# A change to a kernel

A Trainium2 kernel in raw Bass. Each change is traced through the code before it is run; then its result is given, and at the end why.

## The inputs

The reference program's inputs, by name, type and shape:

~~~text
x: float32 [100000, 32]
src: int32 [50000]
dst: int32 [50000]
edge_attr_16: float32 [50000, 16]
edge_weight: float32 [50000]
L1_gnn_w: float32 [4, 32, 32]
L1_gnn_fc_w: float32 [1, 64]
L1_gnn_fc_b: float32 [1]
L1_gnn_bias: float32 [32]
L2_gnn_W1: float32 [80, 56]
L2_gnn_b1: float32 [56]
L2_gnn_W2: float32 [56, 32]
L2_gnn_b2: float32 [32]
~~~

## The kernel

This version passes the check below. Parts that the changes do not touch are left out, as marked.

~~~python
from contextlib import ExitStack
import numpy as np
import concourse.bass as bass
from concourse import mybir
ALU = mybir.AluOpType
ACT = mybir.ActivationFunctionType
AX = mybir.AxisListType
F32 = mybir.dt.float32
F16 = mybir.dt.float16
I32 = mybir.dt.int32
P = 128
N = 100000
E = 50000
F = 32
H = 4
A = 16
MID = 56
C = 14
T = 392
CHUNKS = T // C
TURNS = CHUNKS // 2
EP = P * T
ROWS = 784
NP = P * ROWS
NC = ROWS // CHUNKS
LOW = 256
HIGH = 391
PADKEY = (HIGH - 1) * LOW + LOW - 1
RW = 36
WS, WD = 3, 2 + A
CAT = 2 * F + A + 1
BIG = 1.5e38
SKIP = 200000.0
assert T % (2 * C) == 0 and EP >= E and NP >= N and PADKEY >= N and (2 * C) % 4 == 0
def build_gnn(nc, x, src, dst, attr, ew, w, fc_w, fc_b, bias, W1, b1, W2, b2, out):
    mid_table = [nc.dram_tensor(f"mid_table{k}", (EP, W), F32).ap() for k, W in enumerate((WS, WD))]
    edge_table = [nc.dram_tensor(f"edge_table{k}", (EP, W), F32).ap() for k, W in enumerate((WS, WD))]
# ... lines 38 to 41 left out
    with ExitStack() as ctx:
        def sb(name, shape, dt=F32):
            return ctx.enter_context(nc.sbuf_tensor(name, shape, dt))
        def sem(name):
            return ctx.enter_context(nc.semaphore(name))
        def sems(name, n=2):
            return [sem(f"{name}{i}") for i in range(n)]
        digits_row = sb("digits_row", [P, T], F16)
        before = sb("before", [P, P], F16)
        rest = sb("rest", [P, P], F16)
        ones16 = sb("ones16", [P, P], F16)
        first_row = sb("first_row", [P, P])
        ident = sb("ident", [P, P])
        onesT = sb("onesT", [P, T])
# ... lines 56 to 61 left out
        X = sb("X", [P, T, F])
        SEG = sb("SEG", [P, T + 1, F])
        PAY = [SEG[:, :, :].rearrange("p t f -> p (t f)")[:, 0:T * W].rearrange("p (t w) -> p t w", w=W)
               for W in (WS, WD)]
# ... lines 66 to 71 stand in the diff
        whole = [sb(f"whole{k}", [P, T]) for k in range(2)]
        last = [sb(f"last{k}", [P, T]) for k in range(2)]
        deg = [sb(f"deg{k}", [P, T]) for k in range(2)]
        more = sb("more", [P, T])
        tail = sb("tail", [P, T])
        src_row = [sb(f"src_row{k}", [P, T], I32) for k in range(2)]
        dst_row = [sb(f"dst_row{k}", [P, T], I32) for k in range(2)]
        out_row = [sb(f"out_row{k}", [P, T], I32) for k in range(2)]
        a_src = sb("a_src", [P, H, T])
        a_dst = sb("a_dst", [P, H, T])
        seg_flat = SEG[:, :, :].rearrange("p t f -> p (t f)")
# ... lines 83 to 89 stand in the diff
        rank_c = sb("rank_c", [P, C])
        int_c = sb("int_c", [P, 2, C], I32)
        flt_c = sb("flt_c", [P, 2, C])
        row_c = [sb(f"row_c{b}", [P, 2, C], I32) for b in range(2)]
        got = [sb(f"got{b}", [P, 2, C * RW]) for b in range(2)]
        put = [sb(f"put{b}", [P, C * RW]) for b in range(2)]
        attr_c = [sb(f"attr_c{b}", [P, C, WD]) for b in range(2)]
        sums = sb("sums", [P, NC])
# ... lines 98 to 103 stand in the diff
        a_dst_flat = a_dst[:, :, :].rearrange("p h t -> p (h t)")
        a_src_flat = a_src[:, :, :].rearrange("p h t -> p (h t)")
        cat = a_dst_flat[:, 0:C * CAT].rearrange("p (c k) -> p c k", k=CAT)
# ... lines 107 to 112 stand in the diff
            .rearrange("p (c h f) -> p c h f", h=H, f=F)
        node_out = [sb(f"node_out{b}", [P, NC, F]) for b in range(2)]
        w_all = X[:, 0:P, :]
# ... lines 116 to 121 stand in the diff
        endsT = sb("endsT", [F, 2, P])
        carryT = sb("carryT", [F, P + 1])
        carry = sb("carry", [P, F])
        hist_ps = ctx.enter_context(nc.psum_tensor("hist_ps", [P, 512], F32))
        count_ps = [ctx.enter_context(nc.psum_tensor(f"count_ps{b}", [P, 512], F32)) for b in range(2)]
# ... lines 127 to 132 stand in the diff
        consts_iota, consts_load, consts_dve = sem("consts_iota"), sem("consts_load"), sem("consts_dve")
        edges_in = sem("edges_in")
        attr_copied = sem("attr_copied")
        hist_hot, hist_free, hist_done, base_ready = sem("hist_hot"), sem("hist_free"), sem("hist_done"), sem("base_ready")
        rank_hot, rank_free, rank_ready, rank_read, rank_done = (
# ... lines 138 to 143 stand in the diff
        var_ready, std_ready = sem("var_ready"), sem("std_ready")
        got_free = sems("got_free")
        gathers = {n: sems(f"gather_{n}_") for n in ("l0", "l1", "l2", "l3")}
        scatters = {n: sems(f"scatter_{n}_") for n in ("l0", "l1", "l2", "l3")}
        put_ready = sems("put_ready")
        layer_done = sem("layer_done")
        layer_start = sem("layer_start")
        init_in, init_out, init_padded = sems("init_in"), sems("init_out"), sems("init_padded")
        tables_ready = sem("tables_ready")
        h1_ready, h1_stored, h1_loaded, h1_used = sems("h1_ready"), sems("h1_stored"), sems("h1_loaded"), sems("h1_used")
        h1_all = sem("h1_all")
        e_ready, p_ready = sem("e_ready"), sem("p_ready")
        q_ready, q_free, y_ready, y_used = sem("q_ready"), sem("q_free"), sem("y_ready"), sem("y_used")
        turned, copied = sem("turned"), sem("copied")
        attr_loaded, attr_used = sems("attr_loaded"), sems("attr_used")
        cat_ready, cat_used, hid_ready, hid_copied, hid_act, v_ready = (
            sem("cat_ready"), sem("cat_used"), sem("hid_ready"), sem("hid_copied"), sem("hid_act"), sem("v_ready"))
        node_loaded, node_used, node_ready, node_stored = (
            sems("node_loaded"), sems("node_used"), sems("node_ready"), sems("node_stored"))
        nodes_done = sem("nodes_done")
        staging_set = sem("staging_set")
        PRIMED = [s for pair in (*sort_scatter, *scatters.values()) for s in pair]
        PRIME = 16
        primer_row = bias.rearrange("(a n) -> a n", a=1)
        def take(eng, s, n=1):
            eng.wait_ge(s, n)
            eng.sem_inc(s, -n)
# ... lines 171 to 176 stand in the diff
        def _(pool):
            nc.gpsimd.iota(digits_row[:, :], [[1, T]], base=0, channel_multiplier=0,
# ... lines 179 to 184 left out
            pool.drain().then_inc(consts_iota, 1)
            pool.wait_ge(consts_iota, 1)
            nc.gpsimd.affine_select(out=ident[:, :], in_=ident[:, :], compare_op=ALU.not_equal, fill=1.0,
                                    base=0, pattern=[[-1, P]], channel_multiplier=1).then_inc(consts_iota, 1)
            nc.gpsimd.affine_select(out=before[:, :], in_=before[:, :], compare_op=ALU.is_ge, fill=0.0,
                                    base=-1, pattern=[[1, P]], channel_multiplier=-1).then_inc(consts_iota, 1)
            nc.gpsimd.affine_select(out=rest[:, :], in_=rest[:, :], compare_op=ALU.is_ge, fill=0.0,
# ... lines 192 to 198 stand in the diff
                for j in range(C):
                    pool.indirect_dma_start(
                        got[b][:, way, j * width:(j + 1) * width], None, table,
                        bass.IndirectOffsetOnAxis(ap=row_c[b][:, way, j:j + 1], axis=0),
                        bounds_check=N - 1, oob_is_err=False).then_inc(s, 16)
            def scatter(b, table, data, width, s, bound):
                for j in range(C):
                    pool.indirect_dma_start(
# ... lines 207 to 213 stand in the diff
                            take(pool, rows_ready[b])
                            take(pool, pay_ready[b])
                            scatter(b, (mid_table, edge_table)[n][k],
                                    put[b][:, :], W,
                                    sort_scatter[2 * k + n][b], EP - 1)
# ... lines 219 to 224 stand in the diff
                name = f"l{layer}"
                with pool.Fori(0, TURNS) as i:
# ... lines 227 to 234 left out
                with pool.Fori(0, TURNS) as i:
# ... lines 236 to 241 stand in the diff
        @block.sync
        def _(sp):
# ... lines 244 to 249 stand in the diff
            sp.dma_start(fcw_sb[:, :], fc_w.to_broadcast([P, 2 * F])).then_inc(consts_load, 16)
# ... lines 251 to 256 left out
            sp.dma_start(W2_sb[MID:MID + 1, :], b2.rearrange("(a n) -> a n", a=1)).then_inc(consts_load, 16)
# ... lines 258 to 292 stand in the diff
                    take(sp, h1_ready[b])
                    sp.dma_start(h1v[:, i * 2 + b, :], put[b][:, 0:C * F]).then_inc(h1_stored[b], 16)
            for b in range(2):
                take(sp, h1_used[b], 1)
            with sp.Fori(0, TURNS) as i:
                for b in range(2):
                    take(sp, h1_used[b])
                    sp.dma_start(got[b][:, 0, 0:C * F], h1v[:, i * 2 + b, :]).then_inc(h1_loaded[b], 16)
            av = edge_table[1].rearrange("(p t) w -> p t w", t=T)
            sp.wait_ge(layer_done, 2)
            with sp.Fori(0, TURNS) as i:
                for b in range(2):
                    c = i * 2 + b
                    take(sp, attr_used[b])
                    sp.dma_start(attr_c[b][:, :, :], av[:, bass.ts(c, C), :]).then_inc(attr_loaded[b], 16)
                    take(sp, node_used[b])
                    sp.dma_start(node_in[b][:, :, :], x2v[:, bass.ts(c, NC), :]).then_inc(node_loaded[b], 16)
# ... lines 310 to 329 stand in the diff
                        for b in range(2):
# ... lines 331 to 336 stand in the diff
                    nc.scalar.activation(std[:, 0:n], var[:, 0:n], ACT.Sqrt).then_inc(std_ready, 1)
            with act.Fori(0, TURNS) as i:
# ... lines 339 to 341 left out
            with act.Fori(0, TURNS) as i:
# ... lines 343 to 353 stand in the diff
            with act.Fori(0, TURNS) as i:
                for b in range(2):
# ... lines 356 to 358 left out
                    for g, (j0, j1) in enumerate(GROUPS):
                        n = (j1 - j0) * P
                        take(act, turned)
                        nc.scalar.activation(catT[0:CAT, 0:n], turn_ps[g % 2][0:CAT, 0:n], ACT.Copy).then_inc(copied, 1)
# ... lines 363 to 379 left out
        def _(pe):
# ... lines 381 to 383 left out
            def turn_ends():
                take(pe, ends_ready)
                nc.tensor.transpose(carry_ps[0:F, 0:P], ends[:, 0, :], ident[:, :])
# ... lines 387 to 404 stand in the diff
                    with pe.Fori(0, TURNS) as i:
                        for j in range(2 * C):
                            pe.wait_ge(rank_hot, j + 1)
                            nc.tensor.matmul(count_ps[j % 2][:, 0:R], before[:, :], onehot[j % 4][:, 0:R],
                                             start=False, stop=True, skip_group_check=True).then_inc(rank_ready, 1)
                            pe.wait_ge(rank_read, j + 1)
                            nc.tensor.matmul(count_ps[1 - j % 2][:, 0:R], rest[:, :], onehot[(j - 1) % 4][:, 0:R],
# ... lines 412 to 444 stand in the diff
                    take(pe, cat_ready)
                    for g, (j0, j1) in enumerate(GROUPS):
# ... lines 447 to 452 left out
                        nc.tensor.matmul(hid_ps[0:MID, 0:n], W1_sb[:, :], catT[0:CAT, 0:n], start=True, stop=True,
                                         skip_group_check=True).then_inc(hid_ready, 1)
# ... lines 455 to 467 left out
        def _(dve):
            v = nc.vector
            chain = [0]
            def link(ins):
                chain[0] += 1
                ins.then_inc(dve_chain, 1)
                dve.wait_ge(dve_chain, chain[0])
            def chain_end():
                if chain[0]:
                    dve.sem_inc(dve_chain, -chain[0])
                chain[0] = 0
            def per_row(a, n, f=F):
                return a.unsqueeze(2).to_broadcast([P, n, f])
            def per_feature(a, n, f=F):
                return a.unsqueeze(1).to_broadcast([P, n, f])
            def layernorm_relu(src_ap, dst_ap, n):
# ... lines 484 to 491 left out
                link(v.tensor_scalar(dst_ap, cen[:, 0:n, :], 0.0, None, ALU.max))
            def root(n):
# ... lines 494 to 505 stand in the diff
            dve.sem_inc(staging_set, 1)
            dve.wait_ge(consts_load, 16 * 9)
            for side in range(2):
                link(v.tensor_tensor(w_prod, w_all, per_feature(fcw_sb[:, side * F:(side + 1) * F], P), ALU.mult))
# ... lines 510 to 516 stand in the diff
                link(v.tensor_copy(ends[:, 0, 0:f], values))
# ... lines 518 to 529 left out
                    link(v.tensor_tensor_scan(carryT[:, 1:P + 1], endsT[:, 1, :], endsT[:, 0, :], neutral, op0, op))
# ... lines 531 to 575 stand in the diff
                    dve.sem_inc(rank_free, 3)
                    chain_end()
# ... lines 578 to 583 stand in the diff
                                v.tensor_scalar(onehot[g % 4][:, 0:R], digits_row[:, 0:R], digit_c[:, j:j + 1], None,
                                                ALU.is_equal).then_inc(rank_hot, 1)
                            make_hot(0)
                            for j in range(C):
# ... lines 588 to 595 stand in the diff
                            if n == 0:
                                link(v.tensor_copy(int_c[:, 0, :], rank_c[:, :]))
                                link(v.tensor_scalar(int_c[:, 1, :], int_c[:, 0, :], 7, None, ALU.logical_shift_right))
                                link(v.tensor_scalar(int_c[:, 0, :], int_c[:, 0, :], P - 1, None, ALU.bitwise_and))
# ... lines 600 to 613 stand in the diff
                    link(v.tensor_copy(ew_sb[:, :], PAY[0][:, :, 2]))
# ... lines 615 to 630 left out
                carries(ALU.add, deg[k][:, T - 1:T], whole[k][:, T - 1:T], 1)
# ... lines 632 to 637 stand in the diff
                                               SEG[:, bass.ds(c * C, 1), f], neutral_op, op)
                link(ins)
            def give_rows(b, c, sides):
                for way, rows in sides:
                    link(v.tensor_copy(row_c[b][:, way, :], rows[:, bass.ts(c, C)]))
                dve.sem_inc(rows_ready[b], 1)
            def passed(name, b, i, ways):
                landed(dve, "dve", gathers[name][b], (i + 1) * (16 * C * ways))
            def rows_of(b, way, width=F):
                return got[b][:, way, 0:C * width].rearrange("p (c w) -> p c w", w=width)
# ... lines 648 to 669 left out
            def scatter_loop(name, k, body):
                with dve.Fori(0, TURNS) as i:
                    for b in range(2):
                        landed(dve, "dve", scatters[name][b], i * (16 * C) + PRIME)
                        link(v.tensor_copy(row_c[b][:, 1, :], out_row[k][:, bass.ts(i * 2 + b, C)]))
                        body(b, i * 2 + b)
                        dve.sem_inc(put_ready[b], 1)
                    chain_end()
            def neutral_column(value):
                link(v.memset(SEG[:, 0, :], value))
            def with_carry(c, k, dst_ap):
                link(v.tensor_tensor(dst_ap, per_row(whole[k][:, bass.ts(c, C)], C), per_feature(carry[:, :], C), ALU.mult))
                link(v.tensor_tensor(dst_ap, dst_ap, SEG[:, bass.ds(c * C + 1, C), :], ALU.add))
# ... lines 683 to 758 left out
            link(v.reciprocal(a_src[:, :, :], a_src[:, :, :]))
# ... lines 760 to 790 stand in the diff
            link(v.memset(cat, 1.0))
            for b in range(2):
                dve.sem_inc(attr_used[b], 1)
                dve.sem_inc(node_stored[b], 32)
                dve.sem_inc(node_used[b], 1)
# ... lines 796 to 891 left out
~~~

## The check

Each version is built for the chip and then run in the instruction-level simulator with its race detector on. The run must end, and the outputs must be finite and agree with the reference within bounds. A version can fail by a data race, a semaphore race, a deadlock, NaN or inf, wrong values, a read of memory that it has not written, or a refusal by the build. The simulator fills memory that was never written with NaN and refuses most reads of bytes that still belong to an earlier tile.

## Change 1, to the kernel above

~~~diff
--- before.py
+++ after.py
@@ -66,6 +66,7 @@
         scan_in = X[:, :, :].rearrange("p t f -> p (t f)")[:, 0:T * A]
         key_i = sb("key_i", [P, T], I32)
         digit = sb("digit", [P, T])
+        high = sb("high", [P, T])
         ew_sb = sb("ew_sb", [P, T])
         keyf = sb("keyf", [P, T])
         same = [sb(f"same{k}", [P, T]) for k in range(2)]
@@ -83,7 +84,9 @@
         scan_a, scan_b = (seg_flat[:, q * H * T:(q + 1) * H * T].rearrange("p (h t) -> p h t", h=H)
                           for q in range(2))
         onehot = [sb(f"onehot{i}", [P, T], F16) for i in range(4)]
+        high_hot = [sb(f"high_hot{i}", [P, HIGH + 1], F16) for i in range(2)]
         digit_c = sb("digit_c", [P, C])
+        high_c = sb("high_c", [P, C])
         base = sb("base", [P, T])
         hist_sb = sb("hist_sb", [P, T])
         junk = sb("junk", [P, T])
@@ -98,6 +101,7 @@
         var = sb("var", [P, NC])
         std = sb("std", [P, NC])
         cen = sb("cen", [P, NC, F])
+        cen_flat = cen[:, :, :].rearrange("p c f -> p (c f)")
         sqr = sb("sqr", [P, NC, F])
         ha = sb("ha", [P, C, F])
         hb = sb("hb", [P, C, F])
@@ -107,6 +111,7 @@
         catT = a_src_flat[:, 0:4 * P]
         hid = a_src_flat[0:MID, 4 * P:8 * P]
         hidT = a_src_flat[0:MID + 1, 8 * P:12 * P]
+        qT = [a_src_flat[:, q * 4 * P:(q + 1) * 4 * P] for q in range(2)]
         node_in_all = sb("node_in", [P, 2, NC * RW])
         node_in = [node_in_all[:, b, :].rearrange("p (r w) -> p r w", w=RW) for b in range(2)]
         prod = node_in_all[:, :, :].rearrange("p b n -> p (b n)")[:, 0:C * H * F]\
@@ -116,6 +121,12 @@
         w_prod = X[:, P:2 * P, :]
         fcw_sb = sb("fcw_sb", [P, 2 * F])
         primer = sb("primer", [16, F])
+        dst_prev = sb("dst_prev", [P, 1], I32)
+        disorder = sb("disorder", [P, 1])
+        unsorted = sb("unsorted", [1, 1], I32)
+        fix = sb("fix", [P, RW])
+        fix_c = sb("fix_c", [P, RW])
+        fix_row = sb("fix_row", [P, 1], I32)
         edge_prev = sb("edge_prev", [P, 1])
         edge_next = sb("edge_next", [P, 1])
         ends = sb("ends", [P, 2, F])
@@ -127,6 +138,7 @@
         turn_ps = [ctx.enter_context(nc.psum_tensor(f"turn_ps{b}", [P, 512], F32)) for b in range(2)]
         y_ps = ctx.enter_context(nc.psum_tensor("y_ps", [P, 512], F32))
         hid_ps = ctx.enter_context(nc.psum_tensor("hid_ps", [P, 512], F32))
+        y_banks = [y_ps, hid_ps]
         carry_ps = ctx.enter_context(nc.psum_tensor("carry_ps", [P, 512], F32))
         turns = {e: sem(f"turns_{e}") for e in ("dve", "act", "pool", "sp", "pe")}
         dve_chain = sem("dve_chain")
@@ -138,6 +150,10 @@
             sem("rank_hot"), sem("rank_free"), sem("rank_ready"), sem("rank_read"), sem("rank_done"))
         rows_ready, pay_ready = sems("rows_ready"), sems("pay_ready")
         sort_scatter = [sems(f"sort_scatter{n}_") for n in range(4)]
+        high_hot_ready, high_free = sem("high_hot_ready"), sem("high_free")
+        disorder_ready, disorder_sum, unsorted_ready = sem("disorder_ready"), sem("disorder_sum"), sem("unsorted_ready")
+        natural_ready, natural_stored, edges_loaded = sem("natural_ready"), sem("natural_stored"), sem("edges_loaded")
+        q_used, fix_ready, fix_written = sem("q_used"), sem("fix_ready"), sem("fix_written")
         pass_written, pass_loaded, pay_free, pay_made = sem("pass_written"), sem("pass_loaded"), sem("pay_free"), sem("pay_made")
         ends_ready, ends_turned, carry_ready, carry_turned = (
             sem("ends_ready"), sem("ends_turned"), sem("carry_ready"), sem("carry_turned"))
@@ -171,6 +187,9 @@
         def landed(eng, name, s, value):
             eng.wait_ge(s, value)
             eng.sem_inc(turns[name], 1)
+        def dst_unsorted(eng):
+            eng.wait_ge(unsorted_ready, 1)
+            return eng.value_load(unsorted[0:1, 0:1], min_val=0, max_val=1) != 0
         block = ctx.enter_context(nc.Block())
         GROUPS = [(0, 4), (4, 8), (8, 12), (12, 14)]
         @block.gpsimd
@@ -192,7 +211,7 @@
                                     base=0, pattern=[[-1, P]], channel_multiplier=1).then_inc(consts_iota, 1)
             nc.gpsimd.affine_select(out=first_row[:, :], in_=first_row[:, :], compare_op=ALU.is_ge, fill=0.0,
                                     base=0, pattern=[[0, P]], channel_multiplier=-1).then_inc(consts_iota, 1)
-            pool.wait_ge(staging_set, 1)
+            pool.wait_ge(staging_set, 2)
             for n, s in enumerate(PRIMED):
                 pool.dma_start(primer[n:n + 1, :], primer_row).then_inc(s, 16)
             def gather(b, way, table, width, s):
@@ -207,7 +226,7 @@
                         table, bass.IndirectOffsetOnAxis(ap=row_c[b][:, 1, j:j + 1], axis=0),
                         data[:, j * width:(j + 1) * width], None,
                         bounds_check=bound, oob_is_err=False).then_inc(s, 16)
-            for k, W in enumerate((WS, WD)):
+            def sort(k, W):
                 for n in range(2):
                     with pool.Fori(0, TURNS) as i:
                         for b in range(2):
@@ -219,6 +238,9 @@
                     for b in range(2):
                         pool.wait_ge(sort_scatter[2 * k + n][b], PRIME + 16 * C * TURNS)
                     pool.sem_inc(pass_written, 1)
+            sort(0, WS)
+            with pool.If(dst_unsorted(pool)):
+                sort(1, WD)
             for layer, (table, width, ways, target, wide) in enumerate((
                     (x, F, 2, x1_table, F), (x1_table, F, 1, x2_table, RW),
                     (x2_table, RW, 2, x3_table, F), (x3_table, F, 1, out, F))):
@@ -236,6 +258,11 @@
                     for b in range(2):
                         take(pool, put_ready[b])
                         scatter(b, target, put[b][:, :], wide, scatters[name][b], N - 1)
+                if layer == 1:
+                    pool.wait_ge(fix_ready, 1)
+                    pool.indirect_dma_start(target, bass.IndirectOffsetOnAxis(ap=fix_row[:, 0:1], axis=0), fix[:, :],
+                                            None, bounds_check=N - 1, oob_is_err=False).then_inc(fix_written, 16)
+                    pool.wait_ge(fix_written, 16)
                 for b in range(2):
                     pool.wait_ge(scatters[name][b], PRIME + 16 * C * TURNS)
                 pool.sem_inc(layer_done, 1)
@@ -244,6 +271,9 @@
             sp.dma_start(key_i[:, :], src.rearrange("(p t) -> p t", t=T)).then_inc(edges_in, 16)
             sp.dma_start(ew_sb[:, :], ew.rearrange("(p t) -> p t", t=T)).then_inc(edges_in, 16)
             sp.dma_start(src_row[0][:, :], dst.rearrange("(p t) -> p t", t=T)).then_inc(edges_in, 16)
+            sp.wait_ge(staging_set, 1)
+            sp.dma_start(dst_prev[1:P, :], dst.rearrange("(p t) -> p t", t=T)[0:P - 1, T - 1:T],
+                         allow_slow_non_contiguous=True).then_inc(edges_in, 16)
             sp.dma_start(w_all.rearrange("p t f -> p (t f)"),
                          w.rearrange("h f o -> (h f o)").rearrange("(a n) -> a n", a=1)
                          .to_broadcast([P, H * F * F])).then_inc(consts_load, 16)
@@ -258,35 +288,46 @@
             xv = x.rearrange("(p r) f -> p r f", p=P)
             x1v = x1_table.rearrange("(p r) f -> p r f", p=P)
             x2v = x2_table.rearrange("(p r) f -> p r f", p=P)
-            sp.wait_ge(staging_set, 1)
+            sp.wait_ge(staging_set, 2)
+            for b in range(2):
+                sp.sem_inc(init_out[b], 32)
             with sp.Fori(0, TURNS) as i:
                 for b in range(2):
                     c = i * 2 + b
-                    take(sp, node_used[b])
+                    take(sp, init_out[b], 32)
                     sp.dma_start(node_out[b][:, :, :], xv[:, bass.ts(c, NC), :]).then_inc(init_in[b], 16)
                     take(sp, init_padded[b])
                     sp.dma_start(x1v[:, bass.ts(c, NC), :], node_out[b][:, :, :]).then_inc(init_out[b], 16)
                     sp.dma_start(x2v[:, bass.ts(c, NC), :], node_in[b][:, :, :]).then_inc(init_out[b], 16)
             for b in range(2):
-                take(sp, node_used[b])
+                take(sp, init_out[b], 32)
             sp.sem_inc(tables_ready, 1)
-            for k, W in enumerate((WS, WD)):
-                if k == 1:
-                    sp.wait_ge(pay_free, 1)
-                    sp.dma_start(key_i[:, :], dst.rearrange("(p t) -> p t", t=T)).then_inc(edges_in, 16)
-                    sp.dma_start(src_row[1][:, :], src.rearrange("(p t) -> p t", t=T)).then_inc(edges_in, 16)
-                    sp.dma_start(scan_in, attr.rearrange("(p t) a -> p (t a)", t=T)).then_inc(edges_in, 16)
+            def reload(k):
                 for n in range(2):
                     sp.wait_ge(pass_written, 2 * k + n + 1)
-                    rows = (mid_table, edge_table)[n][k]
                     sp.dma_start(PAY[k].rearrange("p t w -> p (t w)"),
-                                 rows.rearrange("(p t) w -> p (t w)", t=T)).then_inc(pass_loaded, 16)
-                    if n == 1:
-                        tv = rows.rearrange("(p t) w -> p t w", t=T)
-                        sp.dma_start(edge_prev[1:P, :], tv[0:P - 1, T - 1, k:k + 1],
-                                     allow_slow_non_contiguous=True).then_inc(pass_loaded, 16)
-                        sp.dma_start(edge_next[0:P - 1, :], tv[1:P, 0, k:k + 1],
-                                     allow_slow_non_contiguous=True).then_inc(pass_loaded, 16)
+                                 (mid_table, edge_table)[n][k].rearrange("(p t) w -> p (t w)", t=T))\
+                        .then_inc(pass_loaded, 16)
+            def load_neighbours(k):
+                tv = edge_table[k].rearrange("(p t) w -> p t w", t=T)
+                sp.dma_start(edge_prev[1:P, :], tv[0:P - 1, T - 1, k:k + 1],
+                             allow_slow_non_contiguous=True).then_inc(edges_loaded, 16)
+                sp.dma_start(edge_next[0:P - 1, :], tv[1:P, 0, k:k + 1],
+                             allow_slow_non_contiguous=True).then_inc(edges_loaded, 16)
+            reload(0)
+            load_neighbours(0)
+            sp.wait_ge(pay_free, 1)
+            sp.dma_start(key_i[:, :], dst.rearrange("(p t) -> p t", t=T)).then_inc(edges_in, 16)
+            sp.dma_start(src_row[1][:, :], src.rearrange("(p t) -> p t", t=T)).then_inc(edges_in, 16)
+            sp.dma_start(scan_in, attr.rearrange("(p t) a -> p (t a)", t=T)).then_inc(edges_in, 16)
+            with sp.If(dst_unsorted(sp)):
+                reload(1)
+            with sp.Else():
+                sp.wait_ge(natural_ready, 1)
+                sp.dma_start(edge_table[1].rearrange("(p t) w -> p (t w)", t=T),
+                             PAY[1].rearrange("p t w -> p (t w)")).then_inc(natural_stored, 16)
+                sp.wait_ge(natural_stored, 16)
+            load_neighbours(1)
             h1v = h1_table.rearrange("p (c n) -> p c n", c=CHUNKS)
             with sp.Fori(0, TURNS) as i:
                 for b in range(2):
@@ -310,20 +351,8 @@
             sp.wait_ge(layer_done, 4)
         @block.scalar
         def _(act):
-            act.wait_ge(staging_set, 1)
-            for b in range(2):
-                act.sem_inc(node_used[b], 1)
-            with act.Fori(0, TURNS) as i:
-                for b in range(2):
-                    take(act, init_in[b], 16)
-                    nc.scalar.activation(node_in[b][:, :, 0:F], node_out[b][:, :, :], ACT.Copy).then_inc(init_padded[b], 1)
-                    take(act, init_out[b], 32)
-                    act.sem_inc(node_used[b], 1)
-            for k, W in enumerate((WS, WD)):
-                if k == 1:
-                    act.wait_ge(edges_in, 16 * 6)
-                    nc.scalar.activation(PAY[1][:, :, 2:WD], scan_in.rearrange("p (t a) -> p t a", a=A),
-                                         ACT.Copy).then_inc(attr_copied, 1)
+            act.wait_ge(staging_set, 2)
+            def sort(k, W):
                 for n in range(2):
                     take(act, pay_made)
                     with act.Fori(0, TURNS) as i:
@@ -331,6 +360,16 @@
                             landed(act, "act", sort_scatter[2 * k + n][b], i * (16 * C) + PRIME)
                             pc = put[b][:, 0:C * W].rearrange("p (c w) -> p c w", w=W)
                             nc.scalar.activation(pc, PAY[k][:, bass.ts(i * 2 + b, C), :], ACT.Copy).then_inc(pay_ready[b], 1)
+                            if k == 0 and n == 0:
+                                take(act, init_in[b], 16)
+                                nc.scalar.activation(node_in[b][:, :, 0:F], node_out[b][:, :, :], ACT.Copy)\
+                                    .then_inc(init_padded[b], 1)
+            sort(0, WS)
+            act.wait_ge(edges_in, 16 * 7)
+            nc.scalar.activation(PAY[1][:, :, 2:WD], scan_in.rearrange("p (t a) -> p t a", a=A),
+                                 ACT.Copy).then_inc(attr_copied, 1)
+            with act.If(dst_unsorted(act)):
+                sort(1, WD)
             def root(n, m=1):
                 for _ in range(m):
                     take(act, var_ready)
@@ -343,11 +382,15 @@
                 root(C, 2)
             take(act, e_ready)
             nc.scalar.activation(a_dst[:, :, :], a_dst[:, :, :], ACT.Exp).then_inc(p_ready, 1)
+            act.sem_inc(q_free, 2)
             with act.Fori(0, TURNS) as i:
                 for b in range(2):
                     for g, (j0, j1) in enumerate(GROUPS):
                         take(act, turned)
-                        nc.scalar.activation(catT[:, 0:(j1 - j0) * P], turn_ps[g % 2][:, 0:(j1 - j0) * P],
+                        if g == 3:
+                            act.sem_inc(q_used, 1)
+                        take(act, q_free)
+                        nc.scalar.activation(qT[g % 2][:, 0:(j1 - j0) * P], turn_ps[g % 2][:, 0:(j1 - j0) * P],
                                              ACT.Copy).then_inc(copied, 1)
             x3v = x3_table.rearrange("(p r) f -> p r f", p=P)
             ov = out.rearrange("(p r) f -> p r f", p=P)
@@ -387,18 +430,25 @@
                 nc.tensor.transpose(carry_ps[0:F, P:2 * P], ends[:, 1, :], ident[:, :]).then_inc(ends_turned, 1)
                 take(pe, carry_ready)
                 nc.tensor.transpose(carry_ps[:, 256:256 + F], carryT[:, 0:P], ident[0:F, 0:F]).then_inc(carry_turned, 1)
-            for k in range(2):
+            take(pe, disorder_ready)
+            nc.tensor.matmul(carry_ps[0:1, 0:1], disorder[:, :], onesT[:, 0:1], start=True, stop=True)\
+                .then_inc(disorder_sum, 1)
+            def sort():
                 for n, R in enumerate((LOW, HIGH)):
-                    take(pe, hist_hot)
-                    nc.tensor.matmul(hist_ps[:, 0:R], ones16[:, :], onehot[3][:, 0:R], start=True, stop=True)\
-                        .then_inc(hist_free, 4)
-                    with pe.Fori(0, TURNS) as i:
-                        for j in range(2 * C):
-                            pe.wait_ge(hist_hot, j + 1)
-                            nc.tensor.matmul(hist_ps[:, 0:R], ones16[:, :], onehot[j % 4][:, 0:R],
-                                             start=False, stop=True, skip_group_check=True).then_inc(hist_free, 1)
-                        pe.sem_inc(hist_hot, -2 * C)
+                    if n == 0:
+                        take(pe, hist_hot)
+                        nc.tensor.matmul(hist_ps[:, 0:R], ones16[:, :], onehot[3][:, 0:R], start=True, stop=True)\
+                            .then_inc(hist_free, 4)
+                        with pe.Fori(0, TURNS) as i:
+                            for j in range(2 * C):
+                                pe.wait_ge(hist_hot, j + 1)
+                                nc.tensor.matmul(hist_ps[:, 0:R], ones16[:, :], onehot[j % 4][:, 0:R],
+                                                 start=False, stop=True, skip_group_check=True).then_inc(hist_free, 1)
+                            pe.sem_inc(hist_hot, -2 * C)
                     take(pe, base_ready)
+                    if n == 0:
+                        nc.tensor.matmul(hist_ps[:, 0:HIGH], ones16[:, :], high_hot[1][:, 0:HIGH], start=True,
+                                         stop=True).then_inc(high_free, 2)
                     for q in range(2):
                         nc.tensor.matmul(count_ps[q][:, 0:R], first_row[:, :], base[:, 0:R], start=True, stop=True,
                                          skip_group_check=True)
@@ -412,33 +462,42 @@
                                              start=False, stop=True, skip_group_check=True).then_inc(rank_free, 1)
                             nc.tensor.matmul(count_ps[1 - j % 2][:, 0:R], ones16[:, :], onehot[j % 4][:, 0:R],
                                              start=False, stop=True, skip_group_check=True).then_inc(rank_done, 1)
+                            if n == 0:
+                                pe.wait_ge(high_hot_ready, j + 1)
+                                nc.tensor.matmul(hist_ps[:, 0:HIGH], ones16[:, :], high_hot[j % 2][:, 0:HIGH],
+                                                 start=False, stop=True, skip_group_check=True).then_inc(high_free, 1)
+                        if n == 0:
+                            pe.sem_inc(high_hot_ready, -2 * C)
                         pe.sem_inc(rank_hot, -2 * C)
                         pe.sem_inc(rank_read, -2 * C)
-                turn_ends()
+            sort()
+            turn_ends()
+            with pe.If(dst_unsorted(pe)):
+                sort()
+            turn_ends()
             turn_ends()
             for _ in range(5):
                 turn_ends()
             with pe.Fori(0, TURNS) as i:
                 for b in range(2):
                     take(pe, q_ready)
-                    for g, (j0, j1) in enumerate(GROUPS):
+                    def turn(g):
+                        j0, j1 = GROUPS[g]
                         for j in range(j0, j1):
                             t = nc.tensor.transpose(turn_ps[g % 2][:, (j - j0) * P:(j - j0 + 1) * P],
                                                     prod[:, j, :, :].rearrange("p h f -> p (h f)"), ident[:, :])
                         t.then_inc(turned, 1)
-                        if g == 0:
-                            take(pe, y_used)
-                        take(pe, copied)
+                    turn(0)
+                    take(pe, y_used)
+                    for g, (j0, j1) in enumerate(GROUPS):
+                        if g < 3:
+                            turn(g + 1)
+                        pe.wait_ge(copied, g + 1)
                         for j in range(j0, j1):
-                            t = nc.tensor.matmul(y_ps[:, j * F:(j + 1) * F], catT[:, (j - j0) * P:(j - j0 + 1) * P],
+                            t = nc.tensor.matmul(y_banks[b][:, j * F:(j + 1) * F], qT[g % 2][:, (j - j0) * P:(j - j0 + 1) * P],
                                                  w_stack[:, :], start=True, stop=True, skip_group_check=True)
-                        t.then_inc(q_free, 1)
-                        if g == 3:
-                            pe.wait_ge(q_free, 4)
-                            pe.sem_inc(q_free, -4)
-                            pe.sem_inc(y_ready, 1)
-                        else:
-                            pe.wait_ge(q_free, g + 1)
+                        t.then_inc(q_free if g < 3 else y_ready, 1)
+                    pe.sem_inc(copied, -4)
             turn_ends()
             with pe.Fori(0, TURNS) as i:
                 for b in range(2):
@@ -494,12 +553,15 @@
                 dve.sem_inc(var_ready, 1)
                 take(dve, std_ready)
                 link(v.reciprocal(std[:, 0:n], std[:, 0:n]))
+            link(v.memset(dst_prev[:, :], -1))
+            dve.sem_inc(staging_set, 1)
             link(v.memset(onesT[:, :], 1.0))
             for b in range(2):
                 link(v.memset(got[b][:, :, :], 0.0))
                 link(v.memset(put[b][:, :], 0.0))
                 link(v.memset(node_in[b][:, :, :], 0.0))
             link(v.memset(edge_prev[:, :], -1.0))
+            link(v.memset(fix[:, :], 0.0))
             link(v.memset(edge_next[:, :], -1.0))
             link(v.memset(ends[:, :, :], 0.0))
             link(v.memset(carryT[:, :], 0.0))
@@ -510,7 +572,17 @@
                 link(v.tensor_reduce(u_heads[:, side, :, :].rearrange("p h f -> p (h f)"), w_prod, AX.X, ALU.add))
             dve.sem_inc(consts_dve, 1)
             dve.wait_ge(consts_iota, 5)
-            dve.wait_ge(edges_in, 48)
+            dve.wait_ge(edges_in, 64)
+            link(v.tensor_copy(keyf[:, :], src_row[0][:, :]))
+            link(v.tensor_copy(disorder[:, :], dst_prev[:, :]))
+            link(v.tensor_tensor(junk[:, 0:1], keyf[:, 0:1], disorder[:, :], ALU.is_lt))
+            link(v.tensor_tensor(junk[:, 1:T], keyf[:, 1:T], keyf[:, 0:T - 1], ALU.is_lt))
+            link(v.tensor_reduce(disorder[:, :], junk[:, :], AX.X, ALU.add))
+            dve.sem_inc(disorder_ready, 1)
+            take(dve, disorder_sum)
+            link(v.tensor_scalar(junk[0:1, 0:1], carry_ps[0:1, 0:1], 1.0, None, ALU.min))
+            link(v.tensor_copy(unsorted[:, :], junk[0:1, 0:1]))
+            dve.sem_inc(unsorted_ready, 1)
             chain_end()
             def carries(op, values, factors, f, back=False):
                 neutral = 0.0 if op == ALU.add else -BIG
@@ -531,45 +603,43 @@
                 dve.sem_inc(carry_ready, 1)
                 take(dve, carry_turned)
                 link(v.tensor_copy(carry[:, :], carry_ps[:, 256:256 + F]))
-            for k, W in enumerate((WS, WD)):
-                if k == 0:
-                    link(v.tensor_copy(PAY[0][:, :, 0], key_i[:, :]))
-                    link(v.tensor_copy(PAY[0][:, :, 1], src_row[0][:, :]))
-                    link(v.tensor_copy(PAY[0][:, :, 2], ew_sb[:, :]))
-                else:
-                    dve.sem_inc(pay_free, 1)
-                    dve.wait_ge(edges_in, 16 * 6)
-                    dve.wait_ge(attr_copied, 1)
-                    link(v.tensor_copy(PAY[1][:, :, 0], src_row[1][:, :]))
-                    link(v.tensor_copy(PAY[1][:, :, 1], key_i[:, :]))
+            def first_places(R, q_hist):
+                link(v.tensor_copy(hist_sb[:, 0:R], q_hist[:, 0:R]))
+                link(v.tensor_tensor_scan(base[:, 0:R], onesT[:, 0:R], hist_sb[:, 0:R], 0.0, ALU.mult, ALU.add))
+                link(v.tensor_tensor(base[:, 0:R], base[:, 0:R], hist_sb[:, 0:R], ALU.subtract))
+            def sort(k):
                 for n, R in enumerate((LOW, HIGH)):
-                    if n == 1:
-                        dve.wait_ge(pass_loaded, 16 * (1 + 4 * k))
+                    if n == 0:
+                        dve.sem_inc(pay_made, 1)
+                        link(v.tensor_scalar(dst_row[k][:, :], key_i[:, :], 8, None, ALU.logical_shift_right))
+                        link(v.tensor_copy(high[:, :], dst_row[k][:, :]))
+                        link(v.tensor_scalar(key_i[:, :], key_i[:, :], LOW - 1, None, ALU.bitwise_and))
+                        link(v.tensor_copy(digit[:, :], key_i[:, :]))
+                        link(v.memset(onehot[3][:, :], 0.0))
+                        dve.sem_inc(hist_hot, 1)
+                        chain_end()
+                        with dve.Fori(0, TURNS) as i:
+                            for b in range(2):
+                                link(v.tensor_scalar(digit_c[:, :], digit[:, bass.ts(i * 2 + b, C)], 1.0, None, ALU.mult))
+                                for j in range(C):
+                                    g = b * C + j
+                                    dve.wait_ge(hist_free, g + 1)
+                                    v.tensor_scalar(onehot[g % 4][:, 0:R], digits_row[:, 0:R], digit_c[:, j:j + 1], None,
+                                                    ALU.is_equal).then_inc(hist_hot, 1)
+                                v.drain()
+                            dve.sem_inc(hist_free, -2 * C)
+                            chain_end()
+                        take(dve, hist_free, 4)
+                        first_places(R, hist_ps)
+                        link(v.memset(high_hot[1][:, :], 0.0))
+                    else:
+                        take(dve, high_free, 2)
+                        first_places(R, hist_ps)
+                        dve.wait_ge(pass_loaded, 16 * (1 + 2 * k))
+                        dve.sem_inc(pay_made, 1)
                         link(v.tensor_copy(key_i[:, :], PAY[k][:, :, k]))
-                    dve.sem_inc(pay_made, 1)
-                    if n == 0:
-                        link(v.tensor_scalar(key_i[:, :], key_i[:, :], LOW - 1, None, ALU.bitwise_and))
-                    else:
                         link(v.tensor_scalar(key_i[:, :], key_i[:, :], 8, None, ALU.logical_shift_right))
-                    link(v.tensor_copy(digit[:, :], key_i[:, :]))
-                    link(v.memset(onehot[3][:, :], 0.0))
-                    dve.sem_inc(hist_hot, 1)
-                    chain_end()
-                    with dve.Fori(0, TURNS) as i:
-                        for b in range(2):
-                            link(v.tensor_scalar(digit_c[:, :], digit[:, bass.ts(i * 2 + b, C)], 1.0, None, ALU.mult))
-                            for j in range(C):
-                                g = b * C + j
-                                dve.wait_ge(hist_free, g + 1)
-                                v.tensor_scalar(onehot[g % 4][:, 0:R], digits_row[:, 0:R], digit_c[:, j:j + 1], None,
-                                                ALU.is_equal).then_inc(hist_hot, 1)
-                            v.drain()
-                        dve.sem_inc(hist_free, -2 * C)
-                        chain_end()
-                    take(dve, hist_free, 4)
-                    link(v.tensor_copy(hist_sb[:, 0:R], hist_ps[:, 0:R]))
-                    link(v.tensor_tensor_scan(base[:, 0:R], onesT[:, 0:R], hist_sb[:, 0:R], 0.0, ALU.mult, ALU.add))
-                    link(v.tensor_tensor(base[:, 0:R], base[:, 0:R], hist_sb[:, 0:R], ALU.subtract))
+                        link(v.tensor_copy(digit[:, :], key_i[:, :]))
                     link(v.memset(onehot[3][:, :], 0.0))
                     dve.sem_inc(base_ready, 1)
                     dve.sem_inc(rank_read, 1)
@@ -578,6 +648,8 @@
                     with dve.Fori(0, TURNS) as i:
                         for b in range(2):
                             link(v.tensor_scalar(digit_c[:, :], digit[:, bass.ts(i * 2 + b, C)], 1.0, None, ALU.mult))
+                            if n == 0:
+                                link(v.tensor_scalar(high_c[:, :], high[:, bass.ts(i * 2 + b, C)], 1.0, None, ALU.mult))
                             def make_hot(j):
                                 g = b * C + j
                                 dve.wait_ge(rank_free, g + 1)
@@ -588,8 +660,13 @@
                                 g = b * C + j
                                 if j + 1 < C:
                                     make_hot(j + 1)
+                                if n == 0:
+                                    dve.wait_ge(high_free, g + 1)
+                                    v.tensor_scalar(high_hot[g % 2][:, 0:HIGH], digits_row[:, 0:HIGH], high_c[:, j:j + 1],
+                                                    None, ALU.is_equal).then_inc(high_hot_ready, 1)
                                 dve.wait_ge(rank_ready, g + 1)
-                                v.tensor_tensor_reduce((junk, hist_sb)[g % 2][:, 0:R], count_ps[g % 2][:, 0:R], onehot[g % 4][:, 0:R],
+                                v.tensor_tensor_reduce((junk, hist_sb)[g % 2][:, 0:R], count_ps[g % 2][:, 0:R],
+                                                       onehot[g % 4][:, 0:R],
                                                        1.0, 0.0, ALU.mult, ALU.add, rank_c[:, j:j + 1]).then_inc(rank_read, 1)
                             landed(dve, "dve", sort_scatter[2 * k + n][b], i * (16 * C) + PRIME)
                             v.drain()
@@ -600,14 +677,19 @@
                                 link(v.tensor_copy(flt_c[:, :, :], int_c[:, :, :]))
                                 link(v.scalar_tensor_tensor(out=rank_c[:, :], in0=flt_c[:, 0, :], scalar=float(T),
                                                             in1=flt_c[:, 1, :], op0=ALU.mult, op1=ALU.add))
-                            v.tensor_copy(row_c[b][:, 1, :], rank_c[:, :]).then_inc(rows_ready[b], 1)
+                            link(v.tensor_copy(row_c[b][:, 1, :], rank_c[:, :]))
+                            dve.sem_inc(rows_ready[b], 1)
+                        if n == 0:
+                            dve.sem_inc(high_free, -2 * C)
                         dve.sem_inc(rank_free, -2 * C)
                         dve.sem_inc(rank_ready, -2 * C)
                         chain_end()
                     take(dve, rank_free, 3)
                     take(dve, rank_done, T)
                     take(dve, rank_read)
-                dve.wait_ge(pass_loaded, 16 * (4 + 4 * k))
+                dve.wait_ge(pass_loaded, 16 * (2 + 2 * k))
+            def segments(k):
+                dve.wait_ge(edges_loaded, 32 * (k + 1))
                 S, D = PAY[k][:, :, 0], PAY[k][:, :, 1]
                 link(v.tensor_copy(keyf[:, :], PAY[k][:, :, k]))
                 if k == 0:
@@ -632,6 +714,21 @@
                 link(v.scalar_tensor_tensor(out=deg[k][:, :], in0=whole[k][:, :], scalar=carry[:, 0:1],
                                             in1=deg[k][:, :], op0=ALU.mult, op1=ALU.add))
                 chain_end()
+            link(v.tensor_copy(PAY[0][:, :, 0], key_i[:, :]))
+            link(v.tensor_copy(PAY[0][:, :, 1], src_row[0][:, :]))
+            link(v.tensor_copy(PAY[0][:, :, 2], ew_sb[:, :]))
+            sort(0)
+            segments(0)
+            dve.sem_inc(pay_free, 1)
+            dve.wait_ge(edges_in, 16 * 7)
+            link(v.tensor_copy(PAY[1][:, :, 0], src_row[1][:, :]))
+            link(v.tensor_copy(PAY[1][:, :, 1], key_i[:, :]))
+            dve.wait_ge(attr_copied, 1)
+            dve.sem_inc(natural_ready, 1)
+            chain_end()
+            with dve.If(dst_unsorted(dve)):
+                sort(1)
+            segments(1)
             def scan_chunk(c, data, factors, neutral_op, op):
                 for f in range(F):
                     ins = v.tensor_tensor_scan(SEG[:, bass.ds(c * C + 1, C), f], factors, data[:, :, f],
@@ -760,31 +857,60 @@
             link(v.tensor_tensor(a_dst[:, :, :], a_dst[:, :, :], a_src[:, :, :], ALU.mult))
             link(v.tensor_scalar(a_dst[:, :, :], a_dst[:, :, :], 1.0 / H, None, ALU.mult))
             neutral_column(0.0)
-            dve.sem_inc(y_used, 1)
+            link(v.tensor_tensor(digit[:, :], last[0][:, :], whole[0][:, :], ALU.mult))
+            link(v.tensor_copy(junk[:, :], out_row[0][:, :]))
+            link(v.tensor_tensor(hist_sb[:, 0:T], junk[:, :], digit[:, :], ALU.mult))
+            link(v.tensor_reduce(sums[:, 0:1], hist_sb[:, 0:T], AX.X, ALU.add))
+            link(v.tensor_reduce(sums[:, 1:2], digit[:, :], AX.X, ALU.add))
+            link(v.tensor_scalar(sums[:, 1:2], sums[:, 1:2], -SKIP, SKIP, ALU.mult, ALU.add))
+            link(v.tensor_tensor(sums[:, 0:1], sums[:, 0:1], sums[:, 1:2], ALU.add))
+            link(v.tensor_copy(fix_row[:, :], sums[:, 0:1]))
+            link(v.scalar_tensor_tensor(out=junk[:, :], in0=whole[0][:, :], scalar=SKIP, in1=junk[:, :],
+                                        op0=ALU.mult, op1=ALU.add))
+            link(v.tensor_copy(key_i[:, :], junk[:, :]))
+            def weigh(b, c):
+                take(dve, h1_loaded[b], 16)
+                for h in range(H):
+                    ins = v.tensor_tensor(prod[:, :, h, :], rows_of(b, 0),
+                                          per_row(a_dst[:, h, bass.ts(c, C)], C), ALU.mult)
+                link(ins)
+                dve.sem_inc(h1_used[b], 1)
+                dve.sem_inc(q_ready, 1)
+            def l1_put(b, c, i):
+                take(dve, y_ready)
+                dve.sem_inc(q_free, 1)
+                scan_chunk(c, y_banks[b][:, 0:C * F].rearrange("p (c w) -> p c w", w=F),
+                           same[0][:, bass.ts(c, C)], ALU.mult, ALU.add)
+                dve.sem_inc(y_used, 1)
+                landed(dve, "dve", scatters["l1"][b], i * (16 * C) + PRIME)
+                link(v.tensor_copy(row_c[b][:, 1, :], key_i[:, bass.ts(c, C)]))
+                rows = put[b][:, :].rearrange("p (c w) -> p c w", w=RW)
+                link(v.tensor_tensor(rows[:, :, 0:F], SEG[:, bass.ds(c * C + 1, C), :], X[:, bass.ts(c, C), :], ALU.add))
+                link(v.tensor_scalar(rows[:, :, F], deg[0][:, bass.ts(c, C)], 1.0, None, ALU.mult))
+                dve.sem_inc(put_ready[b], 1)
+                marked = cen_flat[:, 0:C * RW].rearrange("p (c w) -> p c w", w=RW)
+                link(v.tensor_tensor(marked, rows, per_row(digit[:, bass.ts(c, C)], C, RW), ALU.mult))
+                link(v.tensor_reduce(fix_c[:, :], marked.rearrange("p c w -> p w c"), AX.X, ALU.add))
+                link(v.tensor_tensor(fix[:, :], fix[:, :], fix_c[:, :], ALU.add))
+            dve.sem_inc(y_used, 2)
+            weigh(0, 0)
             chain_end()
-            with dve.Fori(0, TURNS) as i:
-                for b in range(2):
-                    c = i * 2 + b
-                    take(dve, h1_loaded[b], 16)
-                    for h in range(H):
-                        ins = v.tensor_tensor(prod[:, :, h, :], rows_of(b, 0),
-                                              per_row(a_dst[:, h, bass.ts(c, C)], C), ALU.mult)
-                    link(ins)
-                    dve.sem_inc(h1_used[b], 1)
-                    dve.sem_inc(q_ready, 1)
-                    take(dve, y_ready)
-                    scan_chunk(c, y_ps[:, 0:C * F].rearrange("p (c w) -> p c w", w=F),
-                               same[0][:, bass.ts(c, C)], ALU.mult, ALU.add)
-                    dve.sem_inc(y_used, 1)
+            with dve.Fori(0, TURNS - 1) as i:
+                for b in range(2):
+                    take(dve, q_used)
+                    weigh(1 - b, i * 2 + b + 1)
+                    l1_put(b, i * 2 + b, i)
                 chain_end()
+            for b in range(2):
+                take(dve, q_used)
+                if b == 0:
+                    weigh(1, CHUNKS - 1)
+                l1_put(b, CHUNKS - 2 + b, TURNS - 1)
+            take(dve, y_used)
             carries(ALU.add, SEG[:, T, :], whole[0][:, T - 1:T], F)
+            link(v.tensor_tensor(fix[:, 0:F], fix[:, 0:F], carry[:, :], ALU.add))
+            dve.sem_inc(fix_ready, 1)
             chain_end()
-            def l1_put(b, c):
-                rows = put[b][:, :].rearrange("p (c w) -> p c w", w=RW)
-                with_carry(c, 0, ha[:, :, :])
-                link(v.tensor_tensor(rows[:, :, 0:F], ha[:, :, :], X[:, bass.ts(c, C), :], ALU.add))
-                link(v.tensor_scalar(rows[:, :, F], deg[0][:, bass.ts(c, C)], 1.0, None, ALU.mult))
-            scatter_loop("l1", 0, l1_put)
             neutral_column(-BIG)
             dve.wait_ge(layer_done, 2)
             link(v.memset(hidT, 1.0))
~~~

### Trace

1. Hunks in order.
- Buffers: `high`, `high_hot[2]`, `high_c`, `cen_flat` over `cen`, `qT[2]` over `a_src`, `dst_prev`, `disorder`, `unsorted`, `fix`, `fix_c`, `fix_row`; `y_banks` pairs `y_ps` with `hid_ps`.
- New semaphores, and `dst_unsorted`, a flag load.
- Pool: `staging_set` 2, second sort under `If`, one extra l1 scatter.
- SP: `dst_prev` load, table init on `init_out`, `reload`, `load_neighbours`, `Else` store.
- ACT: init copies inside sort 0; `If`; l1 copies take `q_free` and write `qT`.
- PE: disorder sum, high histogram in `hist_ps` during the first rank pass, l1 pipelined over two y banks.
- DVE: flag, merged histogram, `sort`/`segments`, l1 pipelined with `weigh`, `l1_put` and `fix`.

2. Flag. `dst_prev` is memset, linked, then `staging_set` becomes 1; SP waits for 1 before loading rows 1 to 127. DVE waits `edges_in` 64, which is four DMAs. `disorder` [128,1] against `onesT[:, 0:1]` gives [1,1] in `carry_ps`; DVE takes `disorder_sum`, clips with min 1.0, copies to `unsorted`, and only then raises `unsorted_ready`. That semaphore is never lowered, so every engine reads one settled value.

3. Table init. SP raises `init_out[b]` by 32 itself and takes it on trip 0. On later trips 32 is exactly the two stores of that b, so no partial fill can meet it. ACT writes `node_in[b]` after `init_in[b]`, which follows that take. Could ACT and SP block each other? ACT's first sort pass needs DVE rows and pool scatters, neither of which waits for SP beyond the early loads; SP reaches `reload(0)` after 28 chunks. No cycle.

4. Merged histogram. `high_hot[1]` is zeroed and linked before `base_ready`; PE's start matmul raises `high_free` to 2. For g=0 DVE waits 1, for g=1 waits 2, and for g=2 waits 3, so matmul 0 has finished reading `high_hot[0]`. At g=27 it waits 28, then subtracts 28. The next turn's g=0 waits 1, meaning old matmul 26 is done. After 14 turns the residue is 2, which `take(dve, high_free, 2)` consumes with all 392 columns counted. `hist_ps` is read for the low histogram before `base_ready`, so its overwrite is ordered. `high` is at most 390, inside 391 columns. `high_c` is replaced only after `v.drain()`.

5. Sort counts. `pass_loaded` gets 16 per reload: waits 16, 32 for k=0 and 48, 64 for k=1. `edges_loaded` 32 then 64. `edges_in` 112 is seven DMAs. On the natural path SP waits `natural_ready`, stores `PAY[1]`, waits, then loads the neighbours; DVE's `segments(1)` waits 64, after that store. `chain_end()` precedes the `If`, and `sort` ends with no link after its last loop, so the chain counter is 0 on either branch. PE still calls `turn_ends` once per segment pass. DVE writes `PAY[1]` columns 0 and 1 while ACT writes columns 2 to 17; the bytes are disjoint.

6. l1 banks and turns. PE `turn(g+1)` writes `turn_ps[(g+1)%2]`, whose previous reader was ACT's copy g-1; `wait_ge(copied, g)` in the earlier trip closes it. For a new chunk all four copies were waited for. `y_used` starts at 2, one credit per bank, returned by DVE after its scan. `prod` is rewritten after `take(dve, q_used)`, raised once the g=3 transposes are done. Counts: 1+26+1=28 `weigh`, 26+2=28 `q_used` takes.

7. `q_free`: who increments it? `act.sem_inc(q_free, 2)`; PE `t.then_inc(q_free if g < 3 else y_ready, 1)`; DVE `dve.sem_inc(q_free, 1)` after `take(dve, y_ready)`. ACT takes one per copy. Cumulative needs in chunk 0: g0 and g1 use the initial 2, g2 the third (PE g0), g3 the fourth (PE g1). Chunk 1: g0 uses the fifth (PE g2); g1 is meant to use the sixth, DVE's credit for chunk 0 g3, because `qT[1]` was last read there.

8. Can another increment be the sixth? PE chunk 1 g0 needs `q_ready`, `y_used` and `copied` 1. DVE executes `weigh(1, 1)`, which raises `q_ready`, before `l1_put(0, 0, 0)`, which takes `y_ready` and raises `q_free`. `y_used` has a second initial credit, so PE does not need DVE's scan. ACT's chunk 1 g0 copy needs only the fifth credit. So PE's chunk 1 g0 matmul may raise `q_free` before, or after, DVE's increment for chunk 0. Nothing orders the two.

9. Does a later wait restore the order? In a middle chunk c, PE takes the `y_used` raised by the scan of chunk c-2, which says nothing about DVE's `q_free` for chunk c-1. `q_used` for chunk c-1 precedes `weigh(c)`, and `weigh(c)` precedes that increment. The ambiguity repeats for every chunk after the first.

10. Is data hurt? If PE's increment meets ACT's chunk 1 g1 take, chunk 0 g3 matmuls precede chunk 1 g0 on PE, and the Trainium skill on TensorE says matmuls complete in program order. So `qT[1]` is free physically and values stay right. The fault is in the semaphore: ACT's wait can be met by a DVE or a PE increment, two engines not ordered with each other. That is a semaphore race by the check's wording.

11. Remaining l1 places. The final `take(dve, y_used)` follows PE's 28 takes (last `y_ready`), leaving 1 as in the single-credit form. `marked` is 14*36=504 floats inside 896. `key_i` pushes carried rows past N by `SKIP`; `fix_row` picks the one last-and-whole row, and `fix` adds `carry` before `fix_ready`. Pool waits `fix_written` before `layer_done`. `fix` is zeroed early. These close.

12. Weighing. Sorting, init, flag and fix hold in the printed lines. The one fault found is the mixed `q_free`: PE and DVE give unordered credits that one ACT wait consumes, met from chunk 1 g1 on. It would not change values, and in usual timing DVE's credit arrives first, so a detector judging only the observed order could let it go. One that judges by ordering would flag it. The forecast is a semaphore race.

Verdict before the run: it fails with a semaphore race (chance of passing: 27 in 100).

### Result

The version failed with a semaphore race.

~~~text
SemaphoreRace: Activation (I-1921) waits for semaphore $194 q_free >= 1, which can be met by DVE (I-6321) (incremented it to 2) and also by PE (I-3081) (incremented it to 2): on hardware the wait may pass after either.
~~~

## Trying a fix

Steps 7 and 8 found it: Activation's I-1921 is `take(act, q_free)`, DVE's I-6321 the increment in `l1_put`, and PE's I-3081 a `t.then_inc`. The g == 1 copy is meant to use DVE's credit, so here that credit gets its own semaphore.

~~~diff
--- before.py
+++ after.py
@@ -155,4 +155,5 @@
         natural_ready, natural_stored, edges_loaded = sem("natural_ready"), sem("natural_stored"), sem("edges_loaded")
         q_used, fix_ready, fix_written = sem("q_used"), sem("fix_ready"), sem("fix_written")
+        q_last = sem("q_last")
         pass_written, pass_loaded, pay_free, pay_made = sem("pass_written"), sem("pass_loaded"), sem("pay_free"), sem("pay_made")
         ends_ready, ends_turned, carry_ready, carry_turned = (
@@ -383,5 +384,6 @@
             take(act, e_ready)
             nc.scalar.activation(a_dst[:, :, :], a_dst[:, :, :], ACT.Exp).then_inc(p_ready, 1)
-            act.sem_inc(q_free, 2)
+            act.sem_inc(q_free, 1)
+            act.sem_inc(q_last, 1)
             with act.Fori(0, TURNS) as i:
                 for b in range(2):
@@ -390,5 +392,5 @@
                         if g == 3:
                             act.sem_inc(q_used, 1)
-                        take(act, q_free)
+                        take(act, q_last if g == 1 else q_free)
                         nc.scalar.activation(qT[g % 2][:, 0:(j1 - j0) * P], turn_ps[g % 2][:, 0:(j1 - j0) * P],
                                              ACT.Copy).then_inc(copied, 1)
@@ -879,5 +881,5 @@
             def l1_put(b, c, i):
                 take(dve, y_ready)
-                dve.sem_inc(q_free, 1)
+                dve.sem_inc(q_last, 1)
                 scan_chunk(c, y_banks[b][:, 0:C * F].rearrange("p (c w) -> p c w", w=F),
                            same[0][:, bass.ts(c, C)], ALU.mult, ALU.add)
~~~

After the initial credits only PE feeds `q_free`, three per chunk against three takes, and only DVE feeds `q_last`, one against one. DVE cannot raise `q_last` twice early, because `y_ready` follows that chunk's g == 1 copy. Each semaphore ends at 1, as `q_free` ended at 2. One semaphore more should fit. The main risk is a second fault in the new l1 end, in the `fix` scatter or in left-out lines, which the stop could have hidden. Chance of passing: 78 in 100.

The patched version passed the check.

The patched version passed, so the new l1 end and the `fix` scatter, feared in the forecast, raised nothing more here; it was not run on a chip. The patch cures the fault: each wait of ACT has one source for its later credits. It gives up one freedom: the g == 1 copy can no longer go ahead on PE's g0 credit before DVE reaches `l1_put`.

## Why change 1 failed

A wait for a count may meet an increment that it did not count, if that increment is ordered after the wait or after those it counted. Here the second engine's increment was ordered after neither.

Before the change PE alone raised `q_free`, waited for it and lowered it, as in `pe.wait_ge(q_free, 4)`.

Data was safe either way, as step 10 argues: the wrong source would not harm data on a chip (not run).

The trace in hindsight. The forecast was right. Step 8 decided it: PE's chunk 1 g0 matmul "may raise `q_free` before, or after, DVE's increment for chunk 0". Steps 7 and 9 hold on a recount.

The result settles step 12's doubt whether a detector might let the mixture go: it did not. Step 10's reading that values stay right agrees with the code and the skill page, but no run shows it. In the patched version the credit counts of step 7 stay as they were, split over two semaphores.

To carry over. For each wait on a counting semaphore, check that every increment the wait did not count is ordered after the wait or after the increments it counted, even where every arrival order leaves the data safe. A software pipeline in which one engine starts the next chunk before another has returned its credit for the last is one place where that order can be missing.
